# A change to a kernel

A Trainium2 kernel in Tile for eight cores. Each change is traced through the code before it is run; then its result is given, and at the end why.

## The inputs

From the reference program:

~~~python
kernel_name = 'mk_flamingo_gated_d1_seqx_r4_7771a1'
~~~

The reference program's inputs, by name, type and shape, before any split over the cores:

~~~text
x: bfloat16 [4, 1024, 256]
ctx_1024: bfloat16 [4, 154, 256]
g_xattn: bfloat16 [1]
g_ffn: bfloat16 [1]
L0_xattn_Wq: bfloat16 [256, 256]
L0_xattn_bq: bfloat16 [256]
L0_xattn_Wk: bfloat16 [256, 256]
L0_xattn_bk: bfloat16 [256]
L0_xattn_Wv: bfloat16 [256, 256]
L0_xattn_bv: bfloat16 [256]
L0_xattn_Wo: bfloat16 [256, 256]
L0_xattn_bo: bfloat16 [256]
L0_ffn_w_fc: bfloat16 [1024, 256]
L0_ffn_b_fc: bfloat16 [1024]
L0_ffn_w_proj: bfloat16 [256, 1024]
L0_ffn_b_proj: bfloat16 [256]
~~~

## The kernel

This version passes the check below.

~~~python
import contextlib
import ml_dtypes
import numpy as np
import concourse.bass as bass
import concourse.tile as tile
from concourse import mybir
ALL = ("core_a", "core_b", "hbm")
AB = ("core_a", "core_b")
GROUPS = [list(range(8))]
BF = mybir.dt.bfloat16
F32 = mybir.dt.float32
U16 = mybir.dt.uint16
U32 = mybir.dt.uint32
AF = mybir.ActivationFunctionType
OP = mybir.AluOpType
AX = mybir.AxisListType
B, S, D, H = 4, 1024, 256, 16
NK = 154
QR = NK // 2
NM = (S - NK) // 2
M0 = 128 - QR
FF = 1024
NEG = -1e10
TINY = float(2.0 ** -126)
def input_shard_spec():
    return {
        "x": (AB, None, None),
        "ctx_1024": (AB, None, None),
        "L0_ffn_w_fc": (ALL, None),
        "L0_ffn_w_proj": (None, ALL),
    }
def _consts():
    eye = np.eye(128, dtype=np.float32)
    z = np.zeros((128, 120), np.float32)
    z[np.arange(128), 56 + np.arange(128) // 16] = 1.0
    toe = np.zeros((128, NK + QR), np.float32)
    u = np.arange(NK + QR)[None, :]
    q = np.arange(128)[:, None]
    toe[(u - QR) > q] = NEG
    return eye, z, toe
def kernel(tc: tile.TileContext, ins: dict, outs: list) -> None:
    nc = tc.nc
    out = outs[0]
    eye, z, toe = _consts()
    c0 = nc.inline_tensor(np.concatenate([eye, z], 1).astype(ml_dtypes.bfloat16), name="c_eye_z")
    c1 = nc.inline_tensor(toe[:QR].astype(ml_dtypes.bfloat16), name="c_toe")
    es = contextlib.ExitStack()
    with es:
        es.enter_context(tc.manual_schedule(engines={
            mybir.EngineType.PE, mybir.EngineType.DVE, mybir.EngineType.Activation, mybir.EngineType.Pool}))
        sb = es.enter_context(tc.sbuf_pool(name="sb", bufs=1))
        wk = es.enter_context(tc.sbuf_pool(name="wk", bufs=4))
        ph = es.enter_context(tc.psum_pool(name="ph", bufs=4))
        pt = es.enter_context(tc.psum_pool(name="pt", bufs=2))
        pf = es.enter_context(tc.psum_pool(name="pf", bufs=2))
        def hbank():
            return ph.tile([128, 512], F32, name="hbank", tag="hbank")
        def tbank():
            return pt.tile([128, 1024], BF, name="tbank", tag="tbank")
        def fbank():
            return pf.tile([128, 512], F32, name="fbank", tag="fbank")
        ones = sb.tile([128, 128], BF, name="ones")
        nc.vector.memset(ones[:], 1.0)
        mhalf = sb.tile([128, 4], F32, name="mhalf")
        nc.vector.memset(mhalf[:], -0.5)
        def fill(lhsT, rhs, n):
            fb = fbank()
            for _ in range(n):
                nc.tensor.matmul(fb[0:lhsT.shape[1], 0:rhs.shape[1]], lhsT=lhsT, rhs=rhs, start=True, stop=True)
        par_sp = nc.sync.partition_id() % 2
        ctx = sb.tile([QR, 2, D], BF, name="ctx")
        nc.scalar.dma_start(out=ctx[:], in_=ins["ctx_1024"][0].rearrange("(t p) d -> p t d", p=QR))
        wsh = sb.tile([128, 512], BF, name="wsh")
        nc.scalar.dma_start(out=wsh[:, 0:256], in_=ins["L0_ffn_w_fc"][:, :])
        nc.scalar.dma_start(out=wsh[:, 256:512].rearrange("p (h k) -> p h k", h=2),
                            in_=ins["L0_ffn_w_proj"][:, :].rearrange("(h p) k -> p h k", p=128))
        def wload(name, eng):
            t = sb.tile([128, 2, D], BF, name="w_" + name)
            eng.dma_start(out=t[:], in_=ins[name][:, :].rearrange("(t p) n -> p t n", p=128))
            return t
        xt = sb.tile([128, 4, D], BF, name="xt")
        xin = ins["x"][0]
        nc.sync.dma_start(out=xt[0:QR, 0, :], in_=xin[bass.ds(par_sp * QR + 2 * NM, QR), :])
        nc.sync.dma_start(out=xt[QR:128, 0, :], in_=xin[bass.ds(par_sp * NM, M0), :])
        cz = sb.tile([128, 248], BF, name="cz")
        nc.scalar.dma_start(out=cz[:], in_=c0[:])
        wo = wload("L0_xattn_Wo", nc.scalar)
        nc.sync.dma_start(out=xt[:, 1:4, :],
                          in_=xin[bass.ds(par_sp * NM + M0, 384), :].rearrange("(p t) d -> p t d", t=3))
        maskb = sb.tile([QR, NK], BF, name="maskb")
        nc.sync.dma_start(out=maskb[:], in_=c1[:, bass.ds(QR - par_sp * QR, NK)])
        warm = sb.tile([128, 1], F32, name="warm")
        nc.scalar.activation(out=warm[:], in_=mhalf[:, 0:1], func=AF.Tanh)
        g2 = sb.tile([128, 2], BF, name="g2")
        brow = sb.tile([1, 4, D], BF, name="brow")
        auxF = sb.tile([128, FF], BF, name="auxF")
        auxP = sb.tile([128, D], BF, name="auxP")
        nc.vector.memset(auxF[:], 0.0)
        nc.vector.memset(auxP[:], 0.0)
        wv = wload("L0_xattn_Wv", nc.gpsimd)
        wkk = wload("L0_xattn_Wk", nc.gpsimd)
        wq = wload("L0_xattn_Wq", nc.gpsimd)
        for i, n in ((2, "L0_xattn_bv"), (3, "L0_xattn_bo")):
            nc.gpsimd.dma_start(out=brow[:, i, :], in_=ins[n][:].unsqueeze(0))
        nc.gpsimd.dma_start(out=g2[:, 0:1], in_=ins["g_xattn"][:].unsqueeze(0).to_broadcast([128, 1]))
        for i, n in ((0, "L0_xattn_bq"), (1, "L0_xattn_bk")):
            nc.gpsimd.dma_start(out=brow[:, i, :], in_=ins[n][:].unsqueeze(0))
        nc.sync.dma_start(out=g2[:, 1:2], in_=ins["g_ffn"][:].unsqueeze(0).to_broadcast([128, 1]))
        nc.sync.dma_start(out=auxF[16:17, :], in_=ins["L0_ffn_b_fc"][:].unsqueeze(0))
        nc.sync.dma_start(out=auxP[64:65, :], in_=ins["L0_ffn_b_proj"][:].unsqueeze(0))
        ident = cz[:, 0:128]
        def Z(c, n):
            return cz[:, 128 + 56 - c:128 + 56 - c + n]
        txa = sb.tile([128, 4, 384], BF, name="txa")
        cha = sb.tile([128, 4, 128], BF, name="cha")
        nc.vector.memset(txa[:, :, 256:384], 0.0)
        nc.vector.memset(txa[:, :, 272:273], 1.0)
        nc.vector.memset(cha[:], 0.0)
        nc.vector.memset(cha[:, :, 64:65], 1.0)
        tx = [txa[:, t, :] for t in range(4)]
        ch = [cha[:, t, :] for t in range(4)]
        fill(ones[:], ones[:], 19)
        tg = sb.tile([128, 2], F32, name="tg")
        vP = sb.tile([QR, 2, H, 17], BF, name="vP")
        nc.vector.memset(vP[:, :, :, 16:17], 1.0)
        ys = [sb.tile([128, D], F32, name="y%d" % t) for t in range(4)]
        onek = sb.tile([1, NK], BF, name="onek")
        nc.vector.memset(onek[:], 1.0)
        x1 = sb.tile([128, 4, D], F32, name="x1")
        mv = sb.tile([128, 5, 2], F32, name="mv")
        st = sb.tile([128, 5, 6], F32, name="st")
        ve = sb.tile([128, 5], F32, name="ve")
        rs = sb.tile([128, 5], F32, name="rs")
        nmu = sb.tile([128, 5], F32, name="nmu")
        def stats(i, src):
            nc.vector.bn_stats(out=st[:, i, :], in_=src)
            nc.vector.bn_aggr(out=mv[:, i, :], in_=st[:, i, :])
            nc.vector.tensor_scalar(out=ve[:, i:i + 1], in0=mv[:, i, 1:2], scalar1=1e-5, scalar2=None, op0=OP.add)
        def rstd(i):
            nc.gpsimd.tensor_tensor(out=rs[:, i:i + 1], in0=ve[:, i:i + 1], in1=mhalf[:, 0:1], op=OP.pow)
        def negmu(i):
            nc.vector.scalar_tensor_tensor(out=nmu[:, i:i + 1], in0=mv[:, i, 0:1], scalar=-1.0,
                                           in1=rs[:, i:i + 1], op0=OP.mult, op1=OP.mult)
        def norm(i, dst, src):
            nc.scalar.activation(out=dst, in_=src, func=AF.Identity, scale=rs[:, i:i + 1], bias=nmu[:, i:i + 1])
        csp = fbank()
        for kk in range(2):
            for t in range(2):
                nc.tensor.matmul(csp[:, kk:kk + 1], lhsT=ctx[:, t, 128 * kk:128 * kk + 128],
                                 rhs=ones[0:QR, 0:1], start=(t == 0), stop=(t == 1))
        cmT = sb.tile([128, 2], BF, name="cmT")
        nc.vector.tensor_scalar(out=cmT[:], in0=csp[:, 0:2], scalar1=1.0 / NK, scalar2=None, op0=OP.mult)
        fill(ones[:], ones[:], 23)
        ctxTp = tbank()
        for kk in range(2):
            for t in range(2):
                nc.tensor.transpose(ctxTp[:, 256 * kk + 128 * t:256 * kk + 128 * t + QR],
                                    ctx[:, t, 128 * kk:128 * kk + 128], ident[0:QR, 0:QR])
        ctxT = sb.tile([128, 2, NK], BF, name="ctxT")
        nc.scalar.copy(out=ctxT[:].rearrange("p k (t j) -> p k t j", t=2),
                       in_=ctxTp[:, 0:512].rearrange("p (k t j) -> p k t j", k=2, t=2)[:, :, :, 0:QR])
        vmp = fbank()
        for m in range(2):
            nc.tensor.matmul(vmp[:, m:m + 1], lhsT=brow[:, 2, 128 * m:128 * m + 128], rhs=ones[0:1, 0:1],
                             start=True, stop=False)
            for kk in range(2):
                nc.tensor.matmul(vmp[:, m:m + 1], lhsT=wv[:, kk, 128 * m:128 * m + 128], rhs=cmT[:, kk:kk + 1],
                                 start=False, stop=(kk == 1))
        wam = sb.tile([128, 16], BF, name="wam")
        w3 = wsh[:].rearrange("p (b k) -> p b k", k=32)
        wc = sb.tile([128, 16], BF, name="wc")
        we = sb.tile([128, 16], BF, name="we")
        wt = sb.tile([128, 512], BF, name="wt")
        wt3 = wt[:].rearrange("p (b k) -> p b k", k=32)
        wqz = sb.tile([128, 512], BF, name="wqz")
        xn = sb.tile([128, D], BF, name="xn")
        vmB = sb.tile([128, 2, 128], BF, name="vmB")
        nc.vector.tensor_reduce(out=wam[:], in_=w3, axis=AX.X, op=OP.max, apply_absolute_value=True)
        nc.vector.bn_stats(out=st[:, 4, :], in_=xt[:, 0, :])
        nc.vector.tensor_scalar(out=we[:].bitcast(U16), in0=wam[:].bitcast(U16), scalar1=0x7F80,
                                scalar2=None, op0=OP.bitwise_and)
        nc.vector.bn_aggr(out=mv[:, 4, :], in_=st[:, 4, :])
        nc.vector.tensor_scalar(out=wc[:], in0=we[:], scalar1=TINY, scalar2=24.0, op0=OP.max, op1=OP.mult)
        nc.vector.tensor_scalar(out=ve[:, 4:5], in0=mv[:, 4, 1:2], scalar1=1e-5, scalar2=None, op0=OP.add)
        wcb = wc[:].unsqueeze(2).to_broadcast([128, 16, 32])
        nc.vector.tensor_tensor(out=wt3, in0=w3, in1=wcb, op=OP.add)
        rstd(4)
        nc.vector.tensor_copy(out=vmB[:], in_=vmp[:, 0:2].unsqueeze(2).to_broadcast([128, 2, 128]))
        negmu(4)
        norm(4, xn[:], xt[:, 0, :])
        nc.vector.tensor_tensor(out=wqz[:].rearrange("p (b k) -> p b k", k=32), in0=wt3, in1=wcb, op=OP.subtract)
        nc.scalar.activation(out=tg[:, 0:1], in_=g2[:, 0:1], func=AF.Tanh)
        fill(ones[:], ones[:], 6)
        kp = fbank()
        for m in range(2):
            nc.tensor.matmul(kp[:, m * NK:m * NK + NK], lhsT=brow[:, 1, 128 * m:128 * m + 128],
                             rhs=onek[:], start=True, stop=False)
            for kk in range(2):
                nc.tensor.matmul(kp[:, m * NK:m * NK + NK], lhsT=wkk[:, kk, 128 * m:128 * m + 128],
                                 rhs=ctxT[:, kk, :], start=False, stop=(kk == 1))
        kT = sb.tile([128, 2, NK], BF, name="kT")
        nc.scalar.copy(out=kT[:].rearrange("p m j -> p (m j)"), in_=kp[:, 0:2 * NK])
        cp = fbank()
        nc.tensor.matmul(cp[:, 0:256], lhsT=ones[0:1, 0:128], rhs=brow[:, 3, :], start=True, stop=False)
        for kk in range(2):
            nc.tensor.matmul(cp[:, 0:256], lhsT=vmB[:, kk, :], rhs=wo[:, kk, :], start=False, stop=(kk == 1))
        xnTp = tbank()
        for kk in range(2):
            nc.tensor.transpose(xnTp[:, 128 * kk:128 * kk + QR], xn[0:QR, 128 * kk:128 * kk + 128],
                                ident[0:QR, 0:QR])
        xnT = sb.tile([128, 2, QR], BF, name="xnT")
        nc.scalar.copy(out=xnT[:], in_=xnTp[:, 0:256].rearrange("p (k j) -> p k j", k=2)[:, :, 0:QR])
        ctg = sb.tile([128, D], F32, name="ctg")
        nc.scalar.activation(out=ctg[:], in_=cp[:, 0:256], func=AF.Copy, scale=tg[:, 0:1])
        wtp = tbank()
        for i in range(4):
            nc.tensor.transpose(wtp[:, 128 * i:128 * i + 128], wqz[:, 128 * i:128 * i + 128], ident)
        wsend = sb.tile([128, 512], BF, name="wsend")
        nc.scalar.copy(out=wsend[:], in_=wtp[:, 0:512])
        wall = sb.tile([128, 8, 512], BF, name="wall")
        with tc.collective(replica_groups=GROUPS, shared_outs=[wall[:]], sems=1) as cc:
            inc = cc.remote_dma_broadcast_einops(wall[:], wsend[:], remote_sem=cc.sems[0],
                                                 repeat="R p f -> S p R f")
            cc.wait_inc(cc.sems[0], inc, acquire=[wall[:]])
        qp = fbank()
        for m in range(2):
            nc.tensor.matmul(qp[:, m * QR:m * QR + QR], lhsT=brow[:, 0, 128 * m:128 * m + 128],
                             rhs=ones[0:1, 0:QR], start=True, stop=False)
            for kk in range(2):
                nc.tensor.matmul(qp[:, m * QR:m * QR + QR], lhsT=wq[:, kk, 128 * m:128 * m + 128],
                                 rhs=xnT[:, kk, :], start=False, stop=(kk == 1))
        nc.vector.scalar_tensor_tensor(out=x1[:, 1, :], in0=cp[:, 0:256], scalar=tg[:, 0:1], in1=xt[:, 1, :],
                                       op0=OP.mult, op1=OP.add)
        stats(1, x1[:, 1, :])
        nc.gpsimd.tensor_tensor(out=x1[:, 2, :], in0=xt[:, 2, :], in1=ctg[:], op=OP.add)
        rstd(1)
        nc.gpsimd.tensor_tensor(out=x1[:, 3, :], in0=xt[:, 3, :], in1=ctg[:], op=OP.add)
        vp = fbank()
        for t in range(2):
            nc.tensor.matmul(vp[0:QR, D * t:D * t + D], lhsT=ones[0:1, 0:QR], rhs=brow[:, 2, :],
                             start=True, stop=False)
            for kk in range(2):
                nc.tensor.matmul(vp[0:QR, D * t:D * t + D], lhsT=ctxT[:, kk, QR * t:QR * t + QR],
                                 rhs=wv[:, kk, :], start=False, stop=(kk == 1))
        qbd = sb.tile([128, 2, 8, QR], BF, name="qbd")
        for m in range(2):
            nc.vector.tensor_tensor(out=qbd[:, m], in0=qp[:, m * QR:m * QR + QR].unsqueeze(1).to_broadcast([128, 8, QR]),
                                    in1=Z(0, 8).unsqueeze(2).to_broadcast([128, 8, QR]), op=OP.mult)
            if m == 0:
                negmu(1)
                stats(2, x1[:, 2, :])
                rstd(2)
        norm(1, ys[1][:], x1[:, 1, :])
        nc.scalar.copy(out=vP[:, :, :, 0:16], in_=vp[0:QR, :].rearrange("p (t h d) -> p t h d", t=2, d=16))
        rv = [sb.tile([128, 8, D], BF, name="rv%d" % t) for t in range(4)]
        xqs = [sb.tile([128, 3, 128], BF, name="xq%d" % t) for t in range(4)]
        def cfrom(am, n, outc, dup):
            e = wk.tile([128, n], F32, name="eb", tag="eb%d" % n)
            nc.vector.tensor_scalar(out=e[:].bitcast(U32), in0=am[:].bitcast(U32), scalar1=0x7F800000,
                                    scalar2=None, op0=OP.bitwise_and)
            nc.vector.tensor_scalar(out=outc, in0=e[:].unsqueeze(2).to_broadcast([128, n, dup]),
                                    scalar1=TINY, scalar2=24.0, op0=OP.max, op1=OP.mult)
        def xamax(t, eng):
            am = wk.tile([128, 8], F32, name="am", tag="am")
            y3 = ys[t][:].rearrange("p (b k) -> p b k", k=32)
            c3 = tx[t][:, 256:272].rearrange("p (b h) -> p b h", h=2)
            nc.vector.tensor_reduce(out=am[:], in_=y3, axis=AX.X, op=OP.max, apply_absolute_value=True)
            cfrom(am, 8, c3, 2)
            eng.tensor_tensor(out=tx[t][:, 0:256].rearrange("p (b k) -> p b k", k=32), in0=y3,
                              in1=c3[:, :, 0:1].to_broadcast([128, 8, 32]), op=OP.add)
        def xtrans(t):
            xp = tbank()
            for kk in range(3):
                nc.tensor.transpose(xp[:, 128 * kk:128 * kk + 128], tx[t][:, 128 * kk:128 * kk + 128], ident)
            nc.scalar.copy(out=xqs[t][:].rearrange("p a b -> p (a b)"), in_=xp[:, 0:384])
        negm = sb.tile([QR, H], BF, name="negm")
        pT = sb.tile([QR, 2, H, QR], BF, name="pT")
        def qk(g):
            lp = hbank()
            hs = list(range(3 * g, min(3 * g + 3, H)))
            n = len(hs)
            reg = lp[0:QR, 0:n * NK].rearrange("p (h k) -> p h k", k=NK)
            nc.tensor.matmul(reg, lhsT=ident[0:QR, 0:QR],
                             rhs=maskb[:].unsqueeze(1).to_broadcast([QR, n, NK]), start=True, stop=False)
            for i, h in enumerate(hs):
                nc.tensor.matmul(lp[0:QR, i * NK:(i + 1) * NK], lhsT=qbd[:, h // 8, h % 8, :],
                                 rhs=kT[:, h // 8, :], start=False, stop=(i == n - 1))
            nc.vector.tensor_reduce(out=negm[:, hs[0]:hs[0] + n], in_=reg, axis=AX.X, op=OP.max, negate=True)
        def kq(h0, n, t):
            lt = hbank()
            reg = lt[0:QR, 0:n * QR].rearrange("p (h k) -> p h k", k=QR)
            nc.tensor.matmul(reg, lhsT=maskb[:, QR * t:QR * t + QR],
                             rhs=ident[0:QR, 0:QR].unsqueeze(1).to_broadcast([QR, n, QR]),
                             start=True, stop=False)
            for a, b_ in ((h0, min(8, h0 + n)), (max(8, h0), h0 + n)):
                if a < b_:
                    nc.tensor.matmul(lt[0:QR, (a - h0) * QR:(b_ - h0) * QR],
                                     lhsT=kT[:, a // 8, QR * t:QR * t + QR],
                                     rhs=qbd[:, a // 8, a % 8:a % 8 + b_ - a, :], start=False, stop=False)
            for i in range(n):
                nc.tensor.matmul(lt[0:QR, i * QR:(i + 1) * QR],
                                 lhsT=negm[:, h0 + i:h0 + i + 1].to_broadcast([QR, QR]),
                                 rhs=ident[0:QR, 0:QR], start=False, stop=(i == n - 1))
            nc.scalar.activation(out=pT[:, t, h0:h0 + n, :].rearrange("p h q -> p (h q)"),
                                 in_=lt[0:QR, 0:n * QR], func=AF.Exp, scale=0.25)
        qk(0)
        stats(3, x1[:, 3, :])
        rstd(3)
        qk(1)
        negmu(2)
        norm(2, ys[2][:], x1[:, 2, :])
        qk(2)
        xamax(1, nc.gpsimd)
        kq(0, 6, 0)
        negmu(3)
        qk(3)
        kq(0, 6, 1)
        norm(3, ys[3][:], x1[:, 3, :])
        qk(4)
        xamax(2, nc.gpsimd)
        kq(6, 6, 0)
        xtrans(1)
        qk(5)
        kq(6, 6, 1)
        xamax(3, nc.gpsimd)
        kq(12, 4, 0)
        xtrans(2)
        kq(12, 4, 1)
        xtrans(3)
        for half in range(2):
            sp = fbank()
            for kk in range(2):
                nc.tensor.matmul(sp[0:16, :], lhsT=Z(8 * kk, 16),
                                 rhs=wall[:, 4 * half:4 * half + 4, 128 * kk:128 * kk + 128],
                                 start=(kk == 0), stop=(kk == 1))
            nc.scalar.activation(out=auxF[0:16, 512 * half:512 * half + 512], in_=sp[0:16, :], func=AF.Copy,
                                 scale=-1.0)
        def psums():
            sp = fbank()
            for j in range(8):
                nc.tensor.matmul(sp[0:64, 0:256], lhsT=Z(8 * j, 64), rhs=wall[:, j, 256:512],
                                 start=(j == 0), stop=(j == 7))
            nc.vector.tensor_scalar(out=auxP[0:64, :], in0=sp[0:64, 0:256], scalar1=-1.0, scalar2=None,
                                    op0=OP.mult)
        aT = sb.tile([128, 2, 128], BF, name="aT")
        nc.gpsimd.tensor_copy(out=aT[:, :, QR:128], in_=vmB[:, :, QR:128])
        def av():
            op_ = fbank()
            for h in range(H):
                for t in range(2):
                    nc.tensor.matmul(op_[0:QR, 17 * h:17 * h + 17], lhsT=pT[:, t, h, :], rhs=vP[:, t, h, :],
                                     start=(t == 0), stop=(t == 1))
            op3 = op_[0:QR, 0:17 * H].rearrange("p (h d) -> p h d", d=17)
            rinv = sb.tile([QR, H], F32, name="rinv")
            nc.vector.reciprocal(out=rinv[:], in_=op3[:, :, 16])
            ob = sb.tile([QR, H, 16], BF, name="ob")
            nc.vector.tensor_tensor(out=ob[:], in0=op3[:, :, 0:16],
                                    in1=rinv[:].unsqueeze(2).to_broadcast([QR, H, 16]), op=OP.mult)
            return ob[:].rearrange("p h d -> p (h d)")
        def otr(obf):
            oTp = tbank()
            for kk in range(2):
                nc.tensor.transpose(oTp[:, 128 * kk:128 * kk + QR], obf[:, 128 * kk:128 * kk + 128],
                                    ident[0:QR, 0:QR])
            nc.vector.tensor_copy(out=aT[:, :, 0:QR],
                                  in_=oTp[:, 0:256].rearrange("p (k j) -> p k j", k=2)[:, :, 0:QR])
        def wo0():
            wop = fbank()
            nc.tensor.matmul(wop[:, 0:256], lhsT=ones[0:1, 0:128], rhs=brow[:, 3, :], start=True, stop=False)
            for kk in range(2):
                nc.tensor.matmul(wop[:, 0:256], lhsT=aT[:, kk, :], rhs=wo[:, kk, :], start=False, stop=(kk == 1))
            nc.vector.scalar_tensor_tensor(out=x1[:, 0, :], in0=wop[:, 0:256], scalar=tg[:, 0:1], in1=xt[:, 0, :],
                                           op0=OP.mult, op1=OP.add)
            stats(0, x1[:, 0, :])
            rstd(0)
        hfs = [sb.tile([128, 2, 512], F32, name="hf%d" % t) for t in range(4)]
        ths = [sb.tile([128, 2, 512], BF, name="th%d" % t) for t in range(4)]
        hqs = [sb.tile([128, 9, 128], BF, name="hq%d" % t) for t in range(4)]
        def fc1(t, half):
            xq = xqs[t]
            hp = hbank()
            for kk in range(2):
                nc.tensor.matmul(hp[:], lhsT=xq[:, kk, :],
                                 rhs=wall[:, 4 * half:4 * half + 4, 128 * kk:128 * kk + 128],
                                 start=(kk == 0), stop=False)
            nc.tensor.matmul(hp[:], lhsT=xq[:, 2, :], rhs=auxF[:, 512 * half:512 * half + 512],
                             start=False, stop=True)
            nc.scalar.activation(out=hfs[t][:, half, :], in_=hp[:], func=AF.Gelu)
        def hquant(t, half, eng):
            h3 = hfs[t][:, half, :].rearrange("p (b k) -> p b k", k=32)
            t3 = ths[t][:, half, :].rearrange("p (b k) -> p b k", k=32)
            am = wk.tile([128, 16], F32, name="amh", tag="amh")
            nc.vector.tensor_reduce(out=am[:], in_=h3, axis=AX.X, op=OP.max, apply_absolute_value=True)
            c3 = ch[t][:, 32 * half:32 * half + 32].rearrange("p (b h) -> p b h", h=2)
            cfrom(am, 16, c3, 2)
            eng.tensor_tensor(out=t3, in0=h3, in1=c3[:, :, 0:1].to_broadcast([128, 16, 32]), op=OP.add)
        def htrans(t, half):
            hqf = hqs[t][:].rearrange("p a b -> p (a b)")
            tp = tbank()
            for j in range(4):
                nc.tensor.transpose(tp[:, 128 * j:128 * j + 128], ths[t][:, half, 128 * j:128 * j + 128], ident)
            if half == 0:
                nc.scalar.copy(out=hqf[:, 0:512], in_=tp[:, 0:512])
            else:
                nc.tensor.transpose(tp[:, 512:640], ch[t], ident)
                nc.scalar.copy(out=hqf[:, 512:1152], in_=tp[:, 0:640])
        def fc2(t, cc):
            hq = hqs[t]
            fp = fbank()
            for j in range(8):
                nc.tensor.matmul(fp[:, 0:256], lhsT=hq[:, j, :], rhs=wall[:, j, 256:512],
                                 start=(j == 0), stop=False)
            nc.tensor.matmul(fp[:, 0:256], lhsT=hq[:, 8, :], rhs=auxP[:], start=False, stop=True)
            ob4 = wk.tile([128, D], BF, name="ob4", tag="ob4")
            nc.vector.scalar_tensor_tensor(out=ob4[:], in0=fp[:, 0:256], scalar=tg[:, 1:2], in1=x1[:, t, :],
                                           op0=OP.mult, op1=OP.add)
            return ob4
        def send(t, ob4, cc):
            inc = cc.remote_dma_broadcast_einops(rv[t][:], ob4[:], remote_sem=cc.sems[t],
                                                 repeat="R p d -> S p R d")
            cc.wait_inc(cc.sems[t], inc, acquire=[rv[t][:]])
            r4 = rv[t][:].rearrange("q (b p) d -> q p b d", p=2)
            om = out[:, 0:2 * NM, :].rearrange("b (p r) d -> r p b d", p=2)
            oa = out[:, 2 * NM:S, :].rearrange("b (p r) d -> r p b d", p=2)
            for p in range(2):
                if t == 0:
                    nc.sync.dma_start(out=oa[:, p], in_=r4[0:QR, p])
                    nc.sync.dma_start(out=om[0:M0, p], in_=r4[QR:128, p])
                else:
                    nc.sync.dma_start(out=om[M0:NM, p].rearrange("(q t) b d -> t q b d", t=3)[t - 1], in_=r4[:, p])
        with tc.collective(replica_groups=GROUPS, shared_outs=[r[:] for r in rv], sems=4) as cc:
            nc.scalar.activation(out=tg[:, 1:2], in_=g2[:, 1:2], func=AF.Tanh)
            fc1(1, 0)
            fc1(1, 1)
            hquant(1, 0, nc.gpsimd)
            obf = av()
            fc1(2, 0)
            hquant(1, 1, nc.gpsimd)
            fc1(2, 1)
            otr(obf)
            wo0()
            psums()
            htrans(1, 0)
            hquant(2, 0, nc.gpsimd)
            htrans(1, 1)
            negmu(0)
            norm(0, ys[0][:], x1[:, 0, :])
            fc1(3, 0)
            hquant(2, 1, nc.gpsimd)
            o = fc2(1, cc)
            fc1(3, 1)
            send(1, o, cc)
            htrans(2, 0)
            xamax(0, nc.gpsimd)
            htrans(2, 1)
            hquant(3, 0, nc.gpsimd)
            xtrans(0)
            hquant(3, 1, nc.gpsimd)
            o = fc2(2, cc)
            fc1(0, 0)
            send(2, o, cc)
            fc1(0, 1)
            htrans(3, 0)
            hquant(0, 0, nc.gpsimd)
            htrans(3, 1)
            hquant(0, 1, nc.vector)
            o = fc2(3, cc)
            send(3, o, cc)
            htrans(0, 0)
            htrans(0, 1)
            o = fc2(0, cc)
            send(0, o, cc)
~~~

## The check

Each version is built for the chip and then run in the instruction-level simulator with its race detector on. The run must end, and the outputs must be finite and agree with the reference within bounds. A version can fail by a data race, a semaphore race, a deadlock, NaN or inf, wrong values, a read of memory that it has not written, or a refusal by the build. The simulator fills memory that was never written with NaN and refuses most reads of bytes that still belong to an earlier tile. Tile gives a tile its slot at its first write; tiles of one tag take their slots in the order in which the code first writes them, while other ready work may be reordered; a deadlock over slots is found when the kernel is built.

## Change 1, to the kernel above

~~~diff
--- before.py
+++ after.py
@@ -97,10 +97,11 @@
         auxP = sb.tile([128, D], BF, name="auxP")
         nc.vector.memset(auxF[:], 0.0)
         nc.vector.memset(auxP[:], 0.0)
+        nc.gpsimd.dma_start(out=brow[:, 2, :], in_=ins["L0_xattn_bv"][:].unsqueeze(0))
         wv = wload("L0_xattn_Wv", nc.gpsimd)
         wkk = wload("L0_xattn_Wk", nc.gpsimd)
         wq = wload("L0_xattn_Wq", nc.gpsimd)
-        for i, n in ((2, "L0_xattn_bv"), (3, "L0_xattn_bo")):
+        for i, n in ((3, "L0_xattn_bo"),):
             nc.gpsimd.dma_start(out=brow[:, i, :], in_=ins[n][:].unsqueeze(0))
         nc.gpsimd.dma_start(out=g2[:, 0:1], in_=ins["g_xattn"][:].unsqueeze(0).to_broadcast([128, 1]))
         for i, n in ((0, "L0_xattn_bq"), (1, "L0_xattn_bk")):
@@ -190,7 +191,14 @@
         norm(4, xn[:], xt[:, 0, :])
         nc.vector.tensor_tensor(out=wqz[:].rearrange("p (b k) -> p b k", k=32), in0=wt3, in1=wcb, op=OP.subtract)
         nc.scalar.activation(out=tg[:, 0:1], in_=g2[:, 0:1], func=AF.Tanh)
-        fill(ones[:], ones[:], 6)
+        vp = hbank()
+        for t in range(2):
+            nc.tensor.matmul(vp[0:QR, D * t:D * t + D], lhsT=ones[0:1, 0:QR], rhs=brow[:, 2, :],
+                             start=True, stop=False)
+            for kk in range(2):
+                nc.tensor.matmul(vp[0:QR, D * t:D * t + D], lhsT=ctxT[:, kk, QR * t:QR * t + QR],
+                                 rhs=wv[:, kk, :], start=False, stop=(kk == 1))
+        fill(ones[:], ones[:], 4)
         kp = fbank()
         for m in range(2):
             nc.tensor.matmul(kp[:, m * NK:m * NK + NK], lhsT=brow[:, 1, 128 * m:128 * m + 128],
@@ -200,6 +208,7 @@
                                  rhs=ctxT[:, kk, :], start=False, stop=(kk == 1))
         kT = sb.tile([128, 2, NK], BF, name="kT")
         nc.scalar.copy(out=kT[:].rearrange("p m j -> p (m j)"), in_=kp[:, 0:2 * NK])
+        fill(ones[:], ones[:], 4)
         cp = fbank()
         nc.tensor.matmul(cp[:, 0:256], lhsT=ones[0:1, 0:128], rhs=brow[:, 3, :], start=True, stop=False)
         for kk in range(2):
@@ -212,6 +221,7 @@
         nc.scalar.copy(out=xnT[:], in_=xnTp[:, 0:256].rearrange("p (k j) -> p k j", k=2)[:, :, 0:QR])
         ctg = sb.tile([128, D], F32, name="ctg")
         nc.scalar.activation(out=ctg[:], in_=cp[:, 0:256], func=AF.Copy, scale=tg[:, 0:1])
+        fill(ones[:], ones[:], 2)
         wtp = tbank()
         for i in range(4):
             nc.tensor.transpose(wtp[:, 128 * i:128 * i + 128], wqz[:, 128 * i:128 * i + 128], ident)
@@ -222,6 +232,7 @@
             inc = cc.remote_dma_broadcast_einops(wall[:], wsend[:], remote_sem=cc.sems[0],
                                                  repeat="R p f -> S p R f")
             cc.wait_inc(cc.sems[0], inc, acquire=[wall[:]])
+        fill(ones[:], ones[:], 4)
         qp = fbank()
         for m in range(2):
             nc.tensor.matmul(qp[:, m * QR:m * QR + QR], lhsT=brow[:, 0, 128 * m:128 * m + 128],
@@ -229,28 +240,19 @@
             for kk in range(2):
                 nc.tensor.matmul(qp[:, m * QR:m * QR + QR], lhsT=wq[:, kk, 128 * m:128 * m + 128],
                                  rhs=xnT[:, kk, :], start=False, stop=(kk == 1))
+        qbd = sb.tile([128, 2, 8, QR], BF, name="qbd")
+        def qblock(m):
+            nc.vector.tensor_tensor(
+                out=qbd[:, m], in0=qp[:, m * QR:m * QR + QR].unsqueeze(1).to_broadcast([128, 8, QR]),
+                in1=Z(0, 8).unsqueeze(2).to_broadcast([128, 8, QR]), op=OP.mult)
         nc.vector.scalar_tensor_tensor(out=x1[:, 1, :], in0=cp[:, 0:256], scalar=tg[:, 0:1], in1=xt[:, 1, :],
                                        op0=OP.mult, op1=OP.add)
+        qblock(0)
         stats(1, x1[:, 1, :])
         nc.gpsimd.tensor_tensor(out=x1[:, 2, :], in0=xt[:, 2, :], in1=ctg[:], op=OP.add)
         rstd(1)
         nc.gpsimd.tensor_tensor(out=x1[:, 3, :], in0=xt[:, 3, :], in1=ctg[:], op=OP.add)
-        vp = fbank()
-        for t in range(2):
-            nc.tensor.matmul(vp[0:QR, D * t:D * t + D], lhsT=ones[0:1, 0:QR], rhs=brow[:, 2, :],
-                             start=True, stop=False)
-            for kk in range(2):
-                nc.tensor.matmul(vp[0:QR, D * t:D * t + D], lhsT=ctxT[:, kk, QR * t:QR * t + QR],
-                                 rhs=wv[:, kk, :], start=False, stop=(kk == 1))
-        qbd = sb.tile([128, 2, 8, QR], BF, name="qbd")
-        for m in range(2):
-            nc.vector.tensor_tensor(out=qbd[:, m], in0=qp[:, m * QR:m * QR + QR].unsqueeze(1).to_broadcast([128, 8, QR]),
-                                    in1=Z(0, 8).unsqueeze(2).to_broadcast([128, 8, QR]), op=OP.mult)
-            if m == 0:
-                negmu(1)
-                stats(2, x1[:, 2, :])
-                rstd(2)
-        norm(1, ys[1][:], x1[:, 1, :])
+        qblock(1)
         nc.scalar.copy(out=vP[:, :, :, 0:16], in_=vp[0:QR, :].rearrange("p (t h d) -> p t h d", t=2, d=16))
         rv = [sb.tile([128, 8, D], BF, name="rv%d" % t) for t in range(4)]
         xqs = [sb.tile([128, 3, 128], BF, name="xq%d" % t) for t in range(4)]
@@ -303,29 +305,38 @@
                                  rhs=ident[0:QR, 0:QR], start=False, stop=(i == n - 1))
             nc.scalar.activation(out=pT[:, t, h0:h0 + n, :].rearrange("p h q -> p (h q)"),
                                  in_=lt[0:QR, 0:n * QR], func=AF.Exp, scale=0.25)
+        fill(ones[:], ones[:], 12)
         qk(0)
+        negmu(1)
+        qk(1)
+        norm(1, ys[1][:], x1[:, 1, :])
+        stats(2, x1[:, 2, :])
+        rstd(2)
+        qk(2)
+        fill(ones[:], ones[:], 4)
+        kq(0, 6, 0)
+        qk(3)
+        fill(ones[:], ones[:], 4)
+        kq(0, 6, 1)
+        xamax(1, nc.gpsimd)
+        qk(4)
         stats(3, x1[:, 3, :])
         rstd(3)
-        qk(1)
+        fill(ones[:], ones[:], 4)
+        kq(6, 6, 0)
         negmu(2)
         norm(2, ys[2][:], x1[:, 2, :])
-        qk(2)
-        xamax(1, nc.gpsimd)
-        kq(0, 6, 0)
+        qk(5)
+        fill(ones[:], ones[:], 4)
+        kq(6, 6, 1)
+        xtrans(1)
+        xamax(2, nc.gpsimd)
+        kq(12, 4, 0)
         negmu(3)
-        qk(3)
-        kq(0, 6, 1)
         norm(3, ys[3][:], x1[:, 3, :])
-        qk(4)
-        xamax(2, nc.gpsimd)
-        kq(6, 6, 0)
-        xtrans(1)
-        qk(5)
-        kq(6, 6, 1)
+        kq(12, 4, 1)
+        xtrans(2)
         xamax(3, nc.gpsimd)
-        kq(12, 4, 0)
-        xtrans(2)
-        kq(12, 4, 1)
         xtrans(3)
         for half in range(2):
             sp = fbank()
~~~

### Trace

1. The diff, hunk by hunk.
 - Loads: the bv DMA into `brow[:, 2, :]` moves ahead of the three weight loads on the gpsimd queue. The loop keeps only index 3.
 - `vp` becomes a tile of tag `hbank` (pool `ph`, 4 slots) instead of `fbank` (pool `pf`, 2 slots). Its matmuls move ahead of `kp`, and `fill(...,6)` becomes `fill(...,4)`.
 - Fills are added after the `kT` copy (4), after `ctg` (2) and after the first collective (4). Each takes one `fbank` tile.
 - `qbd` is written through `qblock(m)`. `negmu(1)`, `stats(2)`, `rstd(2)` and `norm(1, ...)` leave that place.
 - The attention section is reordered: five more fills (12, 4, 4, 4, 4), with qk, kq, stats, norm, xamax and xtrans in a new order.

2. Bias load. `brow` is declared as `sb.tile([1, 4, D], ...)` before the moved DMA. The loop `((3, "L0_xattn_bo"),)` is a one-element tuple of pairs and unpacks correctly. Indices 0 and 1 keep their own loop, so 2, 3, 0, 1 are each written once. The first reader of row 2 is `lhsT=brow[:, 2, ...]` in `vmp`, later in the code, and Tile supplies its semaphore. Closed.

3. Operands of the early `vp`. It reads `ones`, `brow[:, 2, :]`, `ctxT` and `wv`. `ctxT` is written by the `nc.scalar.copy` placed before `vmp`, hence before `vp`. All four have a writer under that name. The output `vp[0:QR, 0:512]` in fp32 is 2 KiB, exactly one bank.
 For t=0: a start=True matmul to columns 0-255, then two accumulates. For t=1: start=True to columns 256-511. The Trainium skill's PSUM page says a first matmul clears the written-bits of the whole bank but not the data. The t=0 group is finished by then, so its sums stay and are only read. Closed: the groups follow one another and use disjoint columns.

4. Does `vp` survive until its copy? The reader is `nc.scalar.copy(out=vP[:, :, :, 0:16], in_=vp[0:QR, :]...)`, ahead of `qk(0)` in the code. Hbank first writes run vp, qk0, qk1, qk2, kq(0,6,0), qk3, kq(0,6,1), qk4, kq(6,6,0), qk5, kq(6,6,1), kq(12,4,0), kq(12,4,1). With rotating slots vp has slot 0 and the fifth tile, kq(0,6,0), takes it after the vP copy.
 On ACT the copy follows kT, xnT, ctg and wsend; none of these needs any hbank tile. So the slot is freed. The ones column of `vP` is column 16, set by an earlier memset, and the copy writes columns 0-15. Closed.

5. Can the added fills deadlock `fbank`? Taking strict rotation as the harsher case, the first writes from the start are: fill19 slot 0, csp 1, fill23 0, vmp 1, fill4 0, kp 1, fill4 0, cp 1, fill2 0, fill4 1, qp 0, fill12 1, fill4 0.
 - kp waits for vmp's reader, the `vmB` copy on DVE. That copy needs only vmp, and DVE work before it needs input loads and Pool's `rstd(4)`.
 - cp waits for the `kT` copy on ACT, which sits behind norm(4) and the tanh; neither needs cp.
 - The fill after the collective would wait for cp's readers: `ctg` on ACT, and `nc.vector.scalar_tensor_tensor(out=x1[:, 1, :], in0=cp[:, 0:256], ...)`, which is later in the code. This is the tightest place.

6. Test of that place. Does the DVE reader of cp need anything PE issues after the blocked fill? It reads cp, `tg[:, 0:1]` and `xt[:, 1, :]`. On DVE it follows the `wqz` subtraction and precedes `qblock(0)`, the first DVE instruction that needs qp. Had `qblock(0)` been placed ahead of it, the loop would close: qblock waits for qp, qp for the fill, the fill for the cp reader. The order printed is the cp reader first, then `qblock(0)`. DVE advances, cp is released, and the fill runs. If any free slot may be taken, the fill reuses fill2's and does not wait for cp's readers. No cycle.

7. Later fbank use. fill12 takes slot 1 after the preceding fill; the next fill4 takes slot 0 and waits for qp's last reader, `qblock(1)`, which DVE reaches after `stats(1)`. That needs only x1[:,1]. Later fills have no readers, so they release as PE finishes. They write `fb[0:128, 0:128]` from `ones`, which was memset early. Closed.

8. qbd and statistics. `qblock(0)` and `qblock(1)` write both halves before `qk(0)` reads `qbd`; the expression matches the removed one. The DVE operand qp is its single PSUM tensor input, with `Z(0, 8)` in SBUF. Legal.
 The chain for tile 1 is stats(1), rstd(1), then negmu(1) after qk(0), then norm(1), then xamax(1). For tile 2: stats(2), rstd(2), negmu(2), norm(2), xamax(2). For tile 3: stats(3), rstd(3), negmu(3), norm(3), xamax(3). Each precedes its user, and x1[:,2] and x1[:,3] are written by Pool before.

9. Cross-engine order in the attention section. Pool: x1[2], rstd(1), x1[3], rstd(2), xamax(1) add, rstd(3), xamax(2) add, the last xamax add. DVE: qk0 max, negmu(1), qk1 max, stats(2), qk2 max, qk3 max, xamax(1), qk4 max, stats(3), negmu(2), qk5 max, xamax(2), negmu(3), xamax(3).
 xamax(1) on DVE needs norm(1) on ACT, which needs only negmu(1), already past. xamax(2) needs norm(2), which on ACT follows the exp of kq(6,6,0). That kq needs negm 6-11, from qk2 and qk3, both past. negmu(3) needs rstd(3), behind the xamax(1) add on Pool, whose inputs come earlier. xamax(3) needs norm(3), behind the exp of kq(12,4,0).

10. Is negm ready for each kq? qk(g) fills heads 3g to 3g+2; qk(5) fills 15. kq(0,6,*) reads 0-5: qk0 and qk1 precede. kq(6,6,*) reads 6-11: qk2 and qk3 precede. kq(12,4,*) reads 12-15: qk4 and qk5 precede. With rotation, kq(12,4,0) takes slot 3, last used by qk4, whose reduction on DVE needs no later PE work. Closed.

11. xtrans. PE runs xtrans(1) after kq(6,6,1) and before kq(12,4,0); it waits for the xamax(1) Pool add, which nothing later on PE gates. xtrans(2) waits for xamax(2), gated by qk5's max and norm(2), both already fed. xtrans(3) needs norm(3) after the exp of kq(12,4,0), earlier on PE. tbank (2 slots) is drained here by ACT copies in matching order, and its sequence of tiles is the old one.

12. Collectives. Neither the broadcast into `wall`, nor `cc.sems[0]`, nor the four-semaphore collective is edited. The fill after the first collective touches no shared buffer. SBUF gains no tile; `ph` and `pf` keep 4 + 2 banks, with `pt` at 2, eight in all.

13. Weighing. The arithmetic is unchanged, and each moved read keeps its writer before it. The riskiest access is the post-collective fill against the bank of cp; the x1[:,1] instruction standing ahead of `qblock(0)` on DVE closes it. The second is vp held in hbank, closed by the vP copy ahead of `qk(0)`. The forecast is a pass.

Verdict before the run: it passes the check (chance of passing: 91 in 100).

### Result

The version passed the check.

## Why change 1 passed

A near version read memory that it had not written, or went out of bounds:

~~~text
concourse.bass_interp.WorkerFailure: Worker process crashed during simulation: 1 (exit code 1), 2 (exit code 1), 3 (exit code 1), 4 (exit code 1), 5 (exit code 1), 6 (exit code 1), 7 (exit code 1), 8 (exit code 1)
Worker 1 raised RuntimeError: Attempt to read data for sbuf tensor x1_189 (id: 31) accessed memory that's uninitialized
(The other workers' errors are in this exception's `raised`, and on stderr.)
~~~

From that version to this one:

~~~diff
--- before.py
+++ after.py
@@ -199,5 +199,4 @@
                 nc.tensor.matmul(vp[0:QR, D * t:D * t + D], lhsT=ctxT[:, kk, QR * t:QR * t + QR],
                                  rhs=wv[:, kk, :], start=False, stop=(kk == 1))
-        norm(1, ys[1][:], x1[:, 1, :])
         fill(ones[:], ones[:], 4)
         kp = fbank()
~~~

The easiest place to break was `norm(1, ys[1][:], x1[:, 1, :])`, which the change lifts out of its old place. It reads `x1[:, 1, :]`, and through `rs` and `nmu` it needs `rstd(1)` and `negmu(1)`. Here it stands after `qk(1)`. Before it in the code come the `scalar_tensor_tensor(out=x1[:, 1, :], in0=cp[:, 0:256], ...)`, then `stats(1, x1[:, 1, :])`, `rstd(1)` and, after `qk(0)`, `negmu(1)`. So all three operands have a writer first.

The near version has one more line: the same `norm(1, ...)` after the early `vp` matmuls and before the `fill(ones[:], ones[:], 4)` that precedes `kp`. At that point no code line has written `x1`; its first writer needs `cp`, allocated only after `kp`. Tile derives a read-after-write wait from writers already traced, so that read waits for nothing. The message names exactly this tensor: "sbuf tensor x1_189 ... accessed memory that's uninitialized". The rule comes from the message and from the code's order.

Under strict rotation, the other close place is `cp` in its two-slot tag: its DVE reader stands ahead of `qblock(0)`, so the fill after the collective and then `qp` can take their slots.

On a chip. No chip run of this version is shown, and a pass in the simulator leaves that open.

The trace in hindsight. The forecast was right. Step 8 decided it: it follows `norm(1)` back through `negmu(1)`, `rstd(1)` and `stats(1)` and says each precedes its user, which is what the near version breaks. It does not quote the `x1[:, 1, :]` write there; step 5 does. Step 13 ranks the bank of `cp` as riskiest, sound but not the risk the near version shows. Recounted: 13 hbank first writes in step 4, kq(0,6,0) the fifth; 13 fbank first writes in step 5; eight banks in step 12. Step 5 has one false detail, which changes no verdict: the DVE work ahead of the `vmB` copy does not need Pool's `rstd(4)`, whose reader `negmu(4)` stands after that copy, while it does need `csp` from PE, through `cmT`. The pass settles the slot doubts of steps 5 to 7, which assumed strict rotation as the harsher case; no run shows which slots were taken.

To carry over. When a change moves a call of a helper such as `norm(1, ...)`, find in code order the first write of each slice it reads, its scale and bias included, and check that each stands ahead of the call's new place.
